# A change to a kernel

A Trainium2 kernel in Tile for eight cores. Each change is traced through the code before it is run; then its result is given, and at the end why.

## The inputs

From the reference program:

~~~python
kernel_name = 'mk_adj_resnorm_d1_adj_r2_4501f5'
~~~

The reference program's inputs, by name, type and shape, before any split over the cores:

~~~text
x: bfloat16 [8192, 128]
adj: bfloat16 [8192, 8192]
L0_gnn_Wq: bfloat16 [128, 128]
L0_gnn_bq: bfloat16 [128]
L0_gnn_Wk: bfloat16 [128, 128]
L0_gnn_bk: bfloat16 [128]
L0_gnn_Wv: bfloat16 [128, 128]
L0_gnn_bv: bfloat16 [128]
L0_gnn_Ws: bfloat16 [128, 128]
L0_gnn_bs: bfloat16 [128]
L0_gnn_Wb: bfloat16 [384, 1]
~~~

## The kernel

This version passes the check below.

~~~python
import math
import concourse.bass as bass
import concourse.tile as tile
from concourse import mybir
BF = mybir.dt.bfloat16
F32 = mybir.dt.float32
ALU = mybir.AluOpType
ACT = mybir.ActivationFunctionType
AX = mybir.AxisListType
N, D, H, C = 8192, 128, 4, 32
R = N // 8
SCALE = 1.0 / math.sqrt(C)
def input_shard_spec():
    return {}
def kernel(tc, ins, outs):
    nc = tc.nc
    out = outs[0]
    pid = nc.partition_id()
    x, adj = ins["x"], ins["adj"]
    x_own = x[:, :].rearrange("(r c) f -> c r f", c=8)[bass.ds(pid, 1)]
    adj_own = adj[:, :].rearrange("(r c) m -> c r m", c=8)[bass.ds(pid, 1)]
    PS = bass.MemoryType.PSUM
    with tc.tile_pool(name="const", bufs=1) as cp, tc.tile_pool(name="work", bufs=3) as wp:
        W = {}
        for k in ("Wq", "Wk", "Wv", "Ws"):
            W[k] = cp.tile([128, 128], BF, name=k)
            nc.scalar.dma_start(out=W[k][:], in_=ins["L0_gnn_" + k][:, :])
        bq = cp.tile([128, 1], BF, name="bq")
        nc.scalar.dma_start(out=bq[:], in_=ins["L0_gnn_bq"][:].rearrange("(p o) -> p o", o=1))
        bv = cp.tile([1, 128], BF, name="bv")
        nc.scalar.dma_start(out=bv[:], in_=ins["L0_gnn_bv"][:].rearrange("(o p) -> o p", o=1))
        bs = cp.tile([1, 128], BF, name="bs")
        nc.scalar.dma_start(out=bs[:], in_=ins["L0_gnn_bs"][:].rearrange("(o p) -> o p", o=1))
        wb = cp.tile([128, 3, 128], BF, name="wb")
        nc.scalar.dma_start(
            out=wb[:], in_=ins["L0_gnn_Wb"][:, :].rearrange("(a f) o -> o a f", a=3).broadcast_to([128, 3, 128])
        )
        xo = cp.tile([128, 8, 128], BF, name="xo")
        nc.scalar.dma_start(out=xo[:], in_=x_own[0].rearrange("(t p) f -> p t f", p=128))
        xT = cp.tile([128, 1, N], BF, name="xT")
        nc.sync.dma_start_transpose(out=xT[:], in_=x[:, :])
        xoT = cp.tile([128, 1, R], BF, name="xoT")
        nc.sync.dma_start_transpose(out=xoT[:], in_=x_own[0])
        ones = cp.tile([1, 128], BF, name="ones")
        nc.vector.memset(ones[:], 1.0)
        ident = cp.tile([128, 128], F32, name="ident")
        iot = cp.tile([128, 128], F32, name="iot")
        nc.gpsimd.iota(iot[:], pattern=[[1, 128]], base=0, channel_multiplier=-1, allow_small_or_imprecise_dtypes=True)
        nc.vector.tensor_scalar(out=ident[:], in0=iot[:], scalar1=0.0, scalar2=None, op0=ALU.is_equal)
        w13 = cp.tile([128, 1, 128], F32, name="w13")
        nc.vector.tensor_tensor(out=w13[:, 0, :], in0=wb[:, 0, :], in1=wb[:, 2, :], op=ALU.add)
        w23 = cp.tile([128, 1, 128], F32, name="w23")
        nc.vector.tensor_tensor(out=w23[:, 0, :], in0=wb[:, 1, :], in1=wb[:, 2, :], op=ALU.subtract)
        kT = cp.tile([128, N], BF, name="kT")
        qT = cp.tile([128, R], BF, name="qT")
        V = cp.tile([128, 64, H, 64], BF, name="V")
        nc.gpsimd.memset(V[:, :, :, 32:64], 1.0)
        outT = cp.tile([128, 2, R], F32, name="outT")
        with tc.tile_pool(name="pre", bufs=3, space=PS) as pp:
            for i in range(R // 512):
                p = pp.tile([128, 512], F32, name="p")
                nc.tensor.matmul(p[:], lhsT=W["Wq"][:], rhs=xoT[:, 0, i * 512 : (i + 1) * 512], start=True, stop=True)
                nc.vector.tensor_scalar(
                    out=qT[:, i * 512 : (i + 1) * 512], in0=p[:], scalar1=bq[:], scalar2=None, op0=ALU.add
                )
            for i in range(N // 512):
                p = pp.tile([128, 512], F32, name="p")
                nc.tensor.matmul(p[:], lhsT=W["Wk"][:], rhs=xT[:, 0, i * 512 : (i + 1) * 512], start=True, stop=True)
                nc.scalar.copy(out=kT[:, i * 512 : (i + 1) * 512], in_=p[:])
                p2 = pp.tile([128, 4, 128], F32, name="p2")
                nc.tensor.matmul(
                    p2[:], lhsT=ones[:], rhs=bv[:].rearrange("p (o f) -> p o f", o=1).broadcast_to([1, 4, 128]), start=True, stop=False
                )
                for j in range(4):
                    b = 4 * i + j
                    nc.tensor.matmul(
                        p2[:, j, :], lhsT=xT[:, 0, b * 128 : (b + 1) * 128], rhs=W["Wv"][:], start=False, stop=j == 3
                    )
                nc.vector.tensor_copy(
                    out=V[:, 4 * i : 4 * i + 4, :, 0:32], in_=p2[:].rearrange("p b (h c) -> p b h c", h=H)
                )
        with tc.tile_pool(name="acc", bufs=1, space=PS) as ap, tc.tile_pool(name="sp", bufs=2, space=PS) as sp, tc.tile_pool(
            name="adjp", bufs=3
        ) as jp, tc.tile_pool(name="ep", bufs=4) as ep:
            acc = [[ap.tile([128, 512], F32, name=f"acc{hp}{hf}") for hf in range(2)] for hp in range(2)]
            for g in range(16):
                at = jp.tile([128, 4, R], BF, name="at")
                nc.sync.dma_start_transpose(out=at[:], in_=adj_own[0][:, g * 512 : (g + 1) * 512])
                mk = jp.tile([128, 4, R], BF, name="mk")
                nc.vector.tensor_scalar(out=mk[:], in0=at[:], scalar1=0.0, scalar2=None, op0=ALU.not_equal)
                for bi in range(4):
                    b = 4 * g + bi
                    for hf in range(2):
                        for hp in range(2):
                            s = sp.tile([128, 2, 512], F32, name="s")
                            for k in range(2):
                                p0 = 32 * (2 * hp + k)
                                nc.tensor.matmul(
                                    s[:, k, :],
                                    lhsT=kT[p0 : p0 + 32, b * 128 : (b + 1) * 128],
                                    rhs=qT[p0 : p0 + 32, hf * 512 : (hf + 1) * 512],
                                    start=True,
                                    stop=True,
                                    tile_position=(p0, 0),
                                )
                            e = ep.tile([128, 2, 512], BF, name="e")
                            nc.scalar.activation(out=e[:], in_=s[:], func=ACT.Exp, scale=SCALE)
                            em = ep.tile([128, 2, 512], BF, name="em")
                            nc.vector.tensor_tensor(
                                out=em[:],
                                in0=e[:],
                                in1=mk[:, bi : bi + 1, hf * 512 : (hf + 1) * 512].broadcast_to([128, 2, 512]),
                                op=ALU.mult,
                            )
                            for k in range(2):
                                nc.tensor.matmul(
                                    acc[hp][hf][64 * k : 64 * k + 64, :],
                                    lhsT=V[:, b, 2 * hp + k, :],
                                    rhs=em[:, k, :],
                                    start=b == 0,
                                    stop=b == 63,
                                    tile_position=(0, 64 * k),
                                )
            for hp in range(2):
                for hf in range(2):
                    eng = nc.vector.tensor_copy if hp else nc.scalar.copy
                    eng(out=outT[:, hp, hf * 512 : (hf + 1) * 512], in_=acc[hp][hf][:])
        with tc.tile_pool(name="fin", bufs=2, space=PS) as fp, tc.tile_pool(name="fs", bufs=1) as fs:
            bsb = fp.tile([128, 8, 128], F32, name="xr_ps", bufs=1)
            for t in range(8):
                nc.tensor.matmul(bsb[:, t, :], lhsT=ones[:], rhs=bs[:], start=True, stop=False)
                nc.tensor.matmul(bsb[:, t, :], lhsT=xoT[:, 0, t * 128 : (t + 1) * 128], rhs=W["Ws"][:], start=False, stop=True)
            xr = fs.tile([128, 8, 128], F32, name="xr")
            nc.scalar.copy(out=xr[:], in_=bsb[:])
            nat = [fp.tile([128, 8, 128], F32, name=f"nat{hp}", bufs=1) for hp in range(2)]
            for t in range(8):
                for hp in range(2):
                    nc.tensor.transpose(out=nat[hp][:, t, :], in_=outT[:, hp, t * 128 : (t + 1) * 128], identity=ident[:])
            den = fs.tile([128, 8, H], F32, name="den")
            o = fs.tile([128, 8, C, H], F32, name="o")
            for hp in range(2):
                d = nat[hp][:].rearrange("p t (k v) -> p t k v", k=2)[:, :, :, 32]
                dz = fs.tile([128, 8, 2], F32, name=f"dz{hp}")
                nc.vector.tensor_scalar(out=dz[:], in0=d, scalar1=0.0, scalar2=None, op0=ALU.is_equal)
                nc.vector.tensor_tensor(out=den[:, :, 2 * hp : 2 * hp + 2], in0=d, in1=dz[:], op=ALU.add)
            rec = fs.tile([128, 8, H], F32, name="rec")
            nc.vector.reciprocal(out=rec[:], in_=den[:])
            for h in range(H):
                hp, k = divmod(h, 2)
                nc.vector.tensor_tensor(
                    out=o[:, :, :, h],
                    in0=nat[hp][:, :, 64 * k : 64 * k + 32],
                    in1=rec[:, :, h : h + 1].broadcast_to([128, 8, C]),
                    op=ALU.mult,
                )
            of = o[:].rearrange("p t c h -> p t (c h)")
            t1 = fs.tile([128, 8, 128], F32, name="t1")
            t2 = fs.tile([128, 8, 128], F32, name="t2")
            nc.vector.tensor_tensor(out=t1[:], in0=of, in1=w13[:].broadcast_to([128, 8, 128]), op=ALU.mult)
            nc.gpsimd.tensor_tensor(out=t2[:], in0=xr[:], in1=w23[:].broadcast_to([128, 8, 128]), op=ALU.mult)
            nc.vector.tensor_tensor(out=t1[:], in0=t1[:], in1=t2[:], op=ALU.add)
            lg = fs.tile([128, 8], F32, name="lg")
            nc.vector.reduce_sum(out=lg[:], in_=t1[:], axis=AX.X)
            beta = fs.tile([128, 8, 1], F32, name="beta")
            nc.scalar.activation(out=beta[:, :, 0], in_=lg[:], func=ACT.Tanh, scale=0.5)
            nc.vector.tensor_scalar(out=beta[:], in0=beta[:], scalar1=0.5, scalar2=0.5, op0=ALU.mult, op1=ALU.add)
            y = fs.tile([128, 8, 128], F32, name="y")
            nc.vector.tensor_tensor(out=y[:], in0=xr[:], in1=of, op=ALU.subtract)
            nc.vector.tensor_tensor(out=y[:], in0=y[:], in1=beta[:].broadcast_to([128, 8, 128]), op=ALU.mult)
            nc.vector.tensor_tensor(out=y[:], in0=y[:], in1=of, op=ALU.add)
            nc.vector.tensor_tensor(out=y[:], in0=y[:], in1=xo[:], op=ALU.add)
            st = fs.tile([128, 8, nc.vector.BN_STATS_DIM], F32, name="st")
            mv = fs.tile([128, 8, nc.vector.BN_AGGR_DIM], F32, name="mv")
            for t in range(8):
                nc.vector.bn_stats(out=st[:, t, :], in_=y[:, t, :])
                nc.vector.bn_aggr(out=mv[:, t, :], in_=st[:, t, :])
            eps = fs.tile([128, 1], F32, name="eps")
            nc.vector.memset(eps[:], 1e-5)
            sd = fs.tile([128, 8], F32, name="sd")
            nc.scalar.activation(out=sd[:], in_=mv[:, :, 1], func=ACT.Sqrt, bias=eps[:])
            rs = fs.tile([128, 8], F32, name="rs")
            nc.vector.reciprocal(out=rs[:], in_=sd[:])
            fin = fs.tile([128, 8, 128], BF, name="fin")
            for t in range(8):
                nc.vector.tensor_scalar(
                    out=fin[:, t, :], in0=y[:, t, :], scalar1=mv[:, t, 0:1], scalar2=rs[:, t : t + 1],
                    op0=ALU.subtract, op1=ALU.mult,
                )
            every = fs.tile([128, 8, 8 * 128], BF, name="every")
            fin2 = fin[:].rearrange("p t f -> p (t f)")
            with tc.collective(replica_groups=[list(range(8))], shared_outs=[every[:]], sems=1) as cc:
                (recv,) = cc.sems
                cc.remote_dma_broadcast_einops(every[:], fin2, remote_sem=recv, repeat="R p f -> S p R f")
                cc.wait_inc(recv, 16, acquire=[every[:]])
            ov = out[:, :].rearrange("(t p r) f -> p r t f", t=8, p=128, r=8)
            for r in range(8):
                eng = nc.sync if r % 2 == 0 else nc.scalar
                eng.dma_start(out=ov[:, r], in_=every[:, r, :].rearrange("p (t f) -> p t f", t=8))
~~~

## The check

Each version is built for the chip and then run in the instruction-level simulator with its race detector on. The run must end, and the outputs must be finite and agree with the reference within bounds. A version can fail by a data race, a semaphore race, a deadlock, NaN or inf, wrong values, a read of memory that it has not written, or a refusal by the build. The simulator fills memory that was never written with NaN and refuses most reads of bytes that still belong to an earlier tile. Tile gives a tile its slot at its first write; tiles of one tag take their slots in the order in which the code first writes them, while other ready work may be reordered; a deadlock over slots is found when the kernel is built.

## Change 1, to the kernel above

~~~diff
--- before.py
+++ after.py
@@ -4,12 +4,22 @@
 from concourse import mybir
 BF = mybir.dt.bfloat16
 F32 = mybir.dt.float32
+I32 = mybir.dt.int32
 ALU = mybir.AluOpType
 ACT = mybir.ActivationFunctionType
 AX = mybir.AxisListType
 N, D, H, C = 8192, 128, 4, 32
 R = N // 8
+RT = 64
 SCALE = 1.0 / math.sqrt(C)
+SAFE = 75.0
+PASSES = [
+    (0, 128, ["D"] * 8),
+    (128, 256, ["D"] * 3 + [(64, 2)] * 5),
+    (384, 256, ["D"] + [(64, 2)] * 2 + [(32, 1)] * 2 + [(64, 4)] * 3),
+    (640, 256, ["D+"] + [(64, 2)] + [(32, 1)] + [(64, 4)] * 5),
+    (896, 128, ["D+"] + [(64, 2)] + [(64, 4)] * 6),
+]
 def input_shard_spec():
     return {}
 def kernel(tc, ins, outs):
@@ -20,15 +30,15 @@
     x_own = x[:, :].rearrange("(r c) f -> c r f", c=8)[bass.ds(pid, 1)]
     adj_own = adj[:, :].rearrange("(r c) m -> c r m", c=8)[bass.ds(pid, 1)]
     PS = bass.MemoryType.PSUM
-    with tc.tile_pool(name="const", bufs=1) as cp, tc.tile_pool(name="work", bufs=3) as wp:
+    with tc.tile_pool(name="const", bufs=1) as cp:
         W = {}
         for k in ("Wq", "Wk", "Wv", "Ws"):
             W[k] = cp.tile([128, 128], BF, name=k)
             nc.scalar.dma_start(out=W[k][:], in_=ins["L0_gnn_" + k][:, :])
         bq = cp.tile([128, 1], BF, name="bq")
         nc.scalar.dma_start(out=bq[:], in_=ins["L0_gnn_bq"][:].rearrange("(p o) -> p o", o=1))
-        bv = cp.tile([1, 128], BF, name="bv")
-        nc.scalar.dma_start(out=bv[:], in_=ins["L0_gnn_bv"][:].rearrange("(o p) -> o p", o=1))
+        bvb = cp.tile([128, 1, 128], BF, name="bvb")
+        nc.scalar.dma_start(out=bvb[:, 0, :], in_=ins["L0_gnn_bv"][:].rearrange("(o p) -> o p", o=1).broadcast_to([128, 128]))
         bs = cp.tile([1, 128], BF, name="bs")
         nc.scalar.dma_start(out=bs[:], in_=ins["L0_gnn_bs"][:].rearrange("(o p) -> o p", o=1))
         wb = cp.tile([128, 3, 128], BF, name="wb")
@@ -37,138 +47,457 @@
         )
         xo = cp.tile([128, 8, 128], BF, name="xo")
         nc.scalar.dma_start(out=xo[:], in_=x_own[0].rearrange("(t p) f -> p t f", p=128))
-        xT = cp.tile([128, 1, N], BF, name="xT")
-        nc.sync.dma_start_transpose(out=xT[:], in_=x[:, :])
         xoT = cp.tile([128, 1, R], BF, name="xoT")
         nc.sync.dma_start_transpose(out=xoT[:], in_=x_own[0])
-        ones = cp.tile([1, 128], BF, name="ones")
-        nc.vector.memset(ones[:], 1.0)
-        ident = cp.tile([128, 128], F32, name="ident")
+        onesr = cp.tile([1, 128], BF, name="onesr")
+        nc.vector.memset(onesr[:], 1.0)
+        onesm = cp.tile([128, 128], BF, name="onesm")
+        nc.vector.memset(onesm[:], 1.0)
         iot = cp.tile([128, 128], F32, name="iot")
         nc.gpsimd.iota(iot[:], pattern=[[1, 128]], base=0, channel_multiplier=-1, allow_small_or_imprecise_dtypes=True)
+        ident = cp.tile([128, 128], F32, name="ident")
         nc.vector.tensor_scalar(out=ident[:], in0=iot[:], scalar1=0.0, scalar2=None, op0=ALU.is_equal)
+        tri = cp.tile([128, 128], BF, name="tri")
+        nc.vector.tensor_scalar(out=tri[:], in0=iot[:], scalar1=0.0, scalar2=None, op0=ALU.is_ge)
+        slots = cp.tile([128, 64, 32], BF, name="slots")
+        nc.gpsimd.iota(slots[:], pattern=[[1, 64], [0, 32]], base=1, channel_multiplier=0, allow_small_or_imprecise_dtypes=True)
         w13 = cp.tile([128, 1, 128], F32, name="w13")
         nc.vector.tensor_tensor(out=w13[:, 0, :], in0=wb[:, 0, :], in1=wb[:, 2, :], op=ALU.add)
         w23 = cp.tile([128, 1, 128], F32, name="w23")
         nc.vector.tensor_tensor(out=w23[:, 0, :], in0=wb[:, 1, :], in1=wb[:, 2, :], op=ALU.subtract)
         kT = cp.tile([128, N], BF, name="kT")
         qT = cp.tile([128, R], BF, name="qT")
-        V = cp.tile([128, 64, H, 64], BF, name="V")
-        nc.gpsimd.memset(V[:, :, :, 32:64], 1.0)
-        outT = cp.tile([128, 2, R], F32, name="outT")
-        with tc.tile_pool(name="pre", bufs=3, space=PS) as pp:
-            for i in range(R // 512):
-                p = pp.tile([128, 512], F32, name="p")
-                nc.tensor.matmul(p[:], lhsT=W["Wq"][:], rhs=xoT[:, 0, i * 512 : (i + 1) * 512], start=True, stop=True)
-                nc.vector.tensor_scalar(
-                    out=qT[:, i * 512 : (i + 1) * 512], in0=p[:], scalar1=bq[:], scalar2=None, op0=ALU.add
-                )
-            for i in range(N // 512):
-                p = pp.tile([128, 512], F32, name="p")
-                nc.tensor.matmul(p[:], lhsT=W["Wk"][:], rhs=xT[:, 0, i * 512 : (i + 1) * 512], start=True, stop=True)
-                nc.scalar.copy(out=kT[:, i * 512 : (i + 1) * 512], in_=p[:])
-                p2 = pp.tile([128, 4, 128], F32, name="p2")
-                nc.tensor.matmul(
-                    p2[:], lhsT=ones[:], rhs=bv[:].rearrange("p (o f) -> p o f", o=1).broadcast_to([1, 4, 128]), start=True, stop=False
-                )
-                for j in range(4):
-                    b = 4 * i + j
-                    nc.tensor.matmul(
-                        p2[:, j, :], lhsT=xT[:, 0, b * 128 : (b + 1) * 128], rhs=W["Wv"][:], start=False, stop=j == 3
-                    )
-                nc.vector.tensor_copy(
-                    out=V[:, 4 * i : 4 * i + 4, :, 0:32], in_=p2[:].rearrange("p b (h c) -> p b h c", h=H)
-                )
-        with tc.tile_pool(name="acc", bufs=1, space=PS) as ap, tc.tile_pool(name="sp", bufs=2, space=PS) as sp, tc.tile_pool(
-            name="adjp", bufs=3
-        ) as jp, tc.tile_pool(name="ep", bufs=4) as ep:
-            acc = [[ap.tile([128, 512], F32, name=f"acc{hp}{hf}") for hf in range(2)] for hp in range(2)]
-            for g in range(16):
-                at = jp.tile([128, 4, R], BF, name="at")
-                nc.sync.dma_start_transpose(out=at[:], in_=adj_own[0][:, g * 512 : (g + 1) * 512])
-                mk = jp.tile([128, 4, R], BF, name="mk")
-                nc.vector.tensor_scalar(out=mk[:], in0=at[:], scalar1=0.0, scalar2=None, op0=ALU.not_equal)
-                for bi in range(4):
-                    b = 4 * g + bi
-                    for hf in range(2):
-                        for hp in range(2):
-                            s = sp.tile([128, 2, 512], F32, name="s")
-                            for k in range(2):
-                                p0 = 32 * (2 * hp + k)
-                                nc.tensor.matmul(
-                                    s[:, k, :],
-                                    lhsT=kT[p0 : p0 + 32, b * 128 : (b + 1) * 128],
-                                    rhs=qT[p0 : p0 + 32, hf * 512 : (hf + 1) * 512],
-                                    start=True,
-                                    stop=True,
-                                    tile_position=(p0, 0),
-                                )
-                            e = ep.tile([128, 2, 512], BF, name="e")
-                            nc.scalar.activation(out=e[:], in_=s[:], func=ACT.Exp, scale=SCALE)
-                            em = ep.tile([128, 2, 512], BF, name="em")
-                            nc.vector.tensor_tensor(
-                                out=em[:],
-                                in0=e[:],
-                                in1=mk[:, bi : bi + 1, hf * 512 : (hf + 1) * 512].broadcast_to([128, 2, 512]),
-                                op=ALU.mult,
-                            )
-                            for k in range(2):
-                                nc.tensor.matmul(
-                                    acc[hp][hf][64 * k : 64 * k + 64, :],
-                                    lhsT=V[:, b, 2 * hp + k, :],
-                                    rhs=em[:, k, :],
-                                    start=b == 0,
-                                    stop=b == 63,
-                                    tile_position=(0, 64 * k),
-                                )
-            for hp in range(2):
-                for hf in range(2):
-                    eng = nc.vector.tensor_copy if hp else nc.scalar.copy
-                    eng(out=outT[:, hp, hf * 512 : (hf + 1) * 512], in_=acc[hp][hf][:])
-        with tc.tile_pool(name="fin", bufs=2, space=PS) as fp, tc.tile_pool(name="fs", bufs=1) as fs:
-            bsb = fp.tile([128, 8, 128], F32, name="xr_ps", bufs=1)
-            for t in range(8):
-                nc.tensor.matmul(bsb[:, t, :], lhsT=ones[:], rhs=bs[:], start=True, stop=False)
-                nc.tensor.matmul(bsb[:, t, :], lhsT=xoT[:, 0, t * 128 : (t + 1) * 128], rhs=W["Ws"][:], start=False, stop=True)
-            xr = fs.tile([128, 8, 128], F32, name="xr")
-            nc.scalar.copy(out=xr[:], in_=bsb[:])
-            nat = [fp.tile([128, 8, 128], F32, name=f"nat{hp}", bufs=1) for hp in range(2)]
-            for t in range(8):
-                for hp in range(2):
-                    nc.tensor.transpose(out=nat[hp][:, t, :], in_=outT[:, hp, t * 128 : (t + 1) * 128], identity=ident[:])
-            den = fs.tile([128, 8, H], F32, name="den")
-            o = fs.tile([128, 8, C, H], F32, name="o")
-            for hp in range(2):
-                d = nat[hp][:].rearrange("p t (k v) -> p t k v", k=2)[:, :, :, 32]
-                dz = fs.tile([128, 8, 2], F32, name=f"dz{hp}")
-                nc.vector.tensor_scalar(out=dz[:], in0=d, scalar1=0.0, scalar2=None, op0=ALU.is_equal)
-                nc.vector.tensor_tensor(out=den[:, :, 2 * hp : 2 * hp + 2], in0=d, in1=dz[:], op=ALU.add)
-            rec = fs.tile([128, 8, H], F32, name="rec")
-            nc.vector.reciprocal(out=rec[:], in_=den[:])
+        V = cp.tile([128, 64, 128], BF, name="V")
+        K = cp.tile([128, 64, 128], BF, name="K")
+        xr = cp.tile([128, 8, 128], F32, name="xr")
+        y = cp.tile([128, 8, 128], F32, name="y")
+        vals = cp.tile([128, 1024], BF, name="vals")
+        lim = cp.tile([128, 1024], BF, name="lim")
+        nc.gpsimd.memset(vals[:], 0.0)
+        nc.gpsimd.memset(lim[:], 0.0)
+        vcol = [0]
+        def epilogue(nat, t0, nt, fs, e2):
+            den = fs.tile([128, nt, 2, 2], F32, name="den")
+            dz = fs.tile([128, nt, 2, 2], F32, name="dz")
+            rec = fs.tile([128, nt, H], F32, name="rec")
+            o = fs.tile([128, nt, C, H], F32, name="o")
+            d = nat.rearrange("p t a (g c) -> p t a g c", g=4)[:, :, :, 2:4, 0]
+            nc.vector.tensor_scalar(out=dz[:], in0=d, scalar1=0.0, scalar2=None, op0=ALU.is_equal)
+            nc.vector.tensor_tensor(out=den[:], in0=d, in1=dz[:], op=ALU.add)
+            nc.vector.reciprocal(out=rec[:], in_=den[:].rearrange("p t a b -> p t (a b)"))
             for h in range(H):
                 hp, k = divmod(h, 2)
                 nc.vector.tensor_tensor(
                     out=o[:, :, :, h],
-                    in0=nat[hp][:, :, 64 * k : 64 * k + 32],
-                    in1=rec[:, :, h : h + 1].broadcast_to([128, 8, C]),
+                    in0=nat[:, :, hp, 32 * k : 32 * k + 32],
+                    in1=rec[:, :, h : h + 1].broadcast_to([128, nt, C]),
                     op=ALU.mult,
                 )
+            nz = fs.tile([128, nt, H], F32, name="nz")
+            e2.tensor_scalar(
+                out=nz[:], in0=dz[:].rearrange("p t a b -> p t (a b)"), scalar1=-1.0, scalar2=1.0, op0=ALU.mult, op1=ALU.add
+            )
             of = o[:].rearrange("p t c h -> p t (c h)")
-            t1 = fs.tile([128, 8, 128], F32, name="t1")
-            t2 = fs.tile([128, 8, 128], F32, name="t2")
-            nc.vector.tensor_tensor(out=t1[:], in0=of, in1=w13[:].broadcast_to([128, 8, 128]), op=ALU.mult)
-            nc.gpsimd.tensor_tensor(out=t2[:], in0=xr[:], in1=w23[:].broadcast_to([128, 8, 128]), op=ALU.mult)
-            nc.vector.tensor_tensor(out=t1[:], in0=t1[:], in1=t2[:], op=ALU.add)
-            lg = fs.tile([128, 8], F32, name="lg")
+            t1 = fs.tile([128, nt, 128], F32, name="t1")
+            t2 = fs.tile([128, nt, 128], F32, name="t2")
+            for t in range(nt):
+                e2.tensor_tensor(
+                    out=t1[:, t, :].rearrange("p (c h) -> p c h", h=H),
+                    in0=bvb[:, 0, :].rearrange("p (h c) -> p c h", h=H),
+                    in1=nz[:, t : t + 1, :].broadcast_to([128, C, H]),
+                    op=ALU.mult,
+                )
+            e2.tensor_tensor(out=of, in0=of, in1=t1[:], op=ALU.add)
+            e2.tensor_tensor(out=t1[:], in0=of, in1=w13[:].broadcast_to([128, nt, 128]), op=ALU.mult)
+            e2.tensor_tensor(out=t2[:], in0=xr[:, t0 : t0 + nt, :], in1=w23[:].broadcast_to([128, nt, 128]), op=ALU.mult)
+            e2.tensor_tensor(out=t1[:], in0=t1[:], in1=t2[:], op=ALU.add)
+            lg = fs.tile([128, nt], F32, name="lg")
             nc.vector.reduce_sum(out=lg[:], in_=t1[:], axis=AX.X)
-            beta = fs.tile([128, 8, 1], F32, name="beta")
+            beta = fs.tile([128, nt, 1], F32, name="beta")
             nc.scalar.activation(out=beta[:, :, 0], in_=lg[:], func=ACT.Tanh, scale=0.5)
-            nc.vector.tensor_scalar(out=beta[:], in0=beta[:], scalar1=0.5, scalar2=0.5, op0=ALU.mult, op1=ALU.add)
-            y = fs.tile([128, 8, 128], F32, name="y")
-            nc.vector.tensor_tensor(out=y[:], in0=xr[:], in1=of, op=ALU.subtract)
-            nc.vector.tensor_tensor(out=y[:], in0=y[:], in1=beta[:].broadcast_to([128, 8, 128]), op=ALU.mult)
-            nc.vector.tensor_tensor(out=y[:], in0=y[:], in1=of, op=ALU.add)
-            nc.vector.tensor_tensor(out=y[:], in0=y[:], in1=xo[:], op=ALU.add)
+            e2.tensor_scalar(out=beta[:], in0=beta[:], scalar1=0.5, scalar2=0.5, op0=ALU.mult, op1=ALU.add)
+            yy = y[:, t0 : t0 + nt, :]
+            e2.tensor_tensor(out=t2[:], in0=xr[:, t0 : t0 + nt, :], in1=of, op=ALU.subtract)
+            e2.tensor_tensor(out=t2[:], in0=t2[:], in1=beta[:].broadcast_to([128, nt, 128]), op=ALU.mult)
+            e2.tensor_tensor(out=t2[:], in0=t2[:], in1=of, op=ALU.add)
+            e2.tensor_tensor(out=yy, in0=t2[:], in1=xo[:, t0 : t0 + nt, :], op=ALU.add)
+        with tc.tile_pool(name="sp", bufs=2, space=PS) as sp, tc.tile_pool(name="kb", bufs=1, space=PS) as kb, tc.tile_pool(
+            name="vb", bufs=1, space=PS
+        ) as vb, tc.tile_pool(name="mb", bufs=1, space=PS) as mb, tc.tile_pool(name="ap", bufs=1, space=PS) as ap, tc.tile_pool(
+            name="adjp", bufs=6
+        ) as jp, tc.tile_pool(name="ep", bufs=4) as ep, tc.tile_pool(name="gp", bufs=2) as gpool, tc.tile_pool(
+            name="fs", bufs=1
+        ) as fs:
+            with tc.tile_pool(name="xp", bufs=1) as xp:
+                xT = xp.tile([128, 1, N], BF, name="xT")
+                for i in range(4):
+                    nc.sync.dma_start_transpose(
+                        out=xT[:, :, i * 2048 : (i + 1) * 2048], in_=x[i * 2048 : (i + 1) * 2048, :]
+                    )
+                for i in range(2):
+                    p = mb.tile([128, 512], F32, name="m")
+                    nc.tensor.matmul(p[:], lhsT=W["Wq"][:], rhs=xoT[:, 0, i * 512 : (i + 1) * 512], start=True, stop=True)
+                    nc.vector.tensor_scalar(
+                        out=qT[:, i * 512 : (i + 1) * 512], in0=p[:], scalar1=bq[:], scalar2=None, op0=ALU.add
+                    )
+                def project(i):
+                    p = kb.tile([128, 512], F32, name="k")
+                    nc.tensor.matmul(p[:], lhsT=W["Wk"][:], rhs=xT[:, 0, i * 512 : (i + 1) * 512], start=True, stop=True)
+                    nc.scalar.copy(out=kT[:, i * 512 : (i + 1) * 512], in_=p[:])
+                    p2 = vb.tile([128, 4, 128], F32, name="v")
+                    for j in range(4):
+                        b = 4 * i + j
+                        nc.tensor.matmul(
+                            p2[:, j, :], lhsT=xT[:, 0, b * 128 : (b + 1) * 128], rhs=W["Wv"][:], start=True, stop=True
+                        )
+                    nc.vector.tensor_copy(out=V[:, 4 * i : 4 * i + 4, :], in_=p2[:])
+                for i in range(16):
+                    project(i)
+                for i in range(4):
+                    nc.sync.dma_start_transpose(
+                        out=K[:, 16 * i : 16 * i + 16, :], in_=kT[:, i * 2048 : (i + 1) * 2048]
+                    )
+                for i in range(2):
+                    p = mb.tile([128, 4, 128], F32, name="m")
+                    for j in range(4):
+                        t = 4 * i + j
+                        nc.tensor.matmul(p[:, j, :], lhsT=onesr[:], rhs=bs[:], start=True, stop=False)
+                        nc.tensor.matmul(
+                            p[:, j, :], lhsT=xoT[:, 0, t * 128 : (t + 1) * 128], rhs=W["Ws"][:], start=False, stop=True
+                        )
+                    nc.scalar.copy(out=xr[:, 4 * i : 4 * i + 4, :], in_=p[:])
+            def load(P, gi):
+                r0, nr, _ = PASSES[P]
+                at = jp.tile([128, 8, 256], BF, name="at")
+                v = at[:].rearrange("p b r -> p (b r)")[:, 0 : 8 * nr].rearrange("p (b r) -> p b r", b=8)
+                nc.sync.dma_start_transpose(out=v, in_=adj_own[0][r0 : r0 + nr, gi * 1024 : (gi + 1) * 1024])
+                return v
+            def dense_mask(at, nb, nr):
+                mk = jp.tile([128, 8, 256], BF, name="mk", bufs=2)
+                v = mk[:].rearrange("p b r -> p (b r)")[:, 0 : 8 * nr].rearrange("p (b r) -> p b r", b=8)
+                nc.vector.tensor_scalar(out=v[:, 0:nb, :], in0=at[:, 0:nb, :], scalar1=0.0, scalar2=None, op0=ALU.not_equal)
+                return v
+            def prep(at, b0, nb, nr, cls):
+                Cs, Ww = cls
+                nk = nr // RT
+                T = nb * nk
+                fi = gpool.tile([128, 32], I32, name="fi")
+                nc.vector.tensor_reduce(
+                    out=fi[:, 0:T].rearrange("p (b k) -> p b k", k=nk),
+                    in_=at[:, b0 : b0 + nb, :].bitcast(I32).rearrange("p b (k w) -> p b k w", k=nk),
+                    axis=AX.X, op=ALU.max, apply_absolute_value=True,
+                )
+                f = gpool.tile([128, 32], BF, name="f")
+                nc.vector.tensor_scalar(out=f[:, 0:T], in0=fi[:, 0:T], scalar1=0, scalar2=None, op0=ALU.not_equal)
+                ps = mb.tile([128, 512], F32, name="m")
+                fw = f[:, 0:T].rearrange("p (w j k) -> p w j k", j=Ww, k=nk)
+                pw = ps[:, 0:T].rearrange("p (w j k) -> p w j k", j=Ww, k=nk)
+                nc.tensor.matmul(ps[:, 0:T], lhsT=tri[:], rhs=f[:, 0:T], start=True, stop=Ww == 1)
+                for j in range(1, Ww):
+                    for i in range(j):
+                        nc.tensor.matmul(
+                            pw[:, :, j, :], lhsT=onesm[:], rhs=fw[:, :, i, :], start=False, stop=j == Ww - 1 and i == j - 1
+                        )
+                c0 = vcol[0]
+                vcol[0] += T
+                assert vcol[0] <= 1024
+                val = vals[:, c0 : c0 + T]
+                nc.gpsimd.memset(lim[:, c0 : c0 + T], float(Cs))
+                nc.vector.tensor_tensor(out=val, in0=ps[:, 0:T], in1=f[:, 0:T], op=ALU.mult)
+                sel = gpool.tile([128, 64, 32], BF, name="sel", bufs=3)
+                sv = sel[:].rearrange("p c t -> p (c t)")[:, 0 : Cs * T].rearrange("p (c t) -> p c t", t=T)
+                nc.vector.tensor_tensor(
+                    out=sv,
+                    in0=slots[:, 0:Cs, 0:T],
+                    in1=val.rearrange("p (o t) -> p o t", o=1).broadcast_to([128, Cs, T]),
+                    op=ALU.is_equal,
+                )
+                return sv
+            def gather_kv(cgs, nk):
+                kp = kb.tile([128, 512], F32, name="k")
+                vp = vb.tile([128, 4, 128], F32, name="v")
+                for ci, (sv, sb, at, ab, gb, cls) in enumerate(cgs):
+                    Cs, Ww = cls
+                    for w in range(128 // Cs):
+                        for j in range(Ww):
+                            bi = w * Ww + j
+                            base = (ci * 128 + w * Cs) * nk
+                            rhs = sv[:, 0:Cs, (sb + bi) * nk : (sb + bi + 1) * nk]
+                            for q in range(4):
+                                nc.tensor.matmul(
+                                    kp[32 * q : 32 * q + 32, base : base + Cs * nk],
+                                    lhsT=K[:, gb + bi, 32 * q : 32 * q + 32],
+                                    rhs=rhs, start=j == 0, stop=j == Ww - 1, tile_position=(0, 32 * q),
+                                )
+                    for k in range(nk):
+                        for j in range(Ww):
+                            for w in range(128 // Cs):
+                                bi = w * Ww + j
+                                for q in range(Cs // 32):
+                                    p0 = w * Cs + 32 * q
+                                    nc.tensor.matmul(
+                                        vp[p0 : p0 + 32, ci * nk + k, :],
+                                        lhsT=sv[:, 32 * q : 32 * q + 32, (sb + bi) * nk + k],
+                                        rhs=V[:, gb + bi, :], start=j == 0, stop=j == Ww - 1, tile_position=(0, p0),
+                                    )
+                ks = gpool.tile([128, 4, 128], BF, name="ks", bufs=4)
+                n = len(cgs)
+                for ci in range(n):
+                    nc.scalar.copy(
+                        out=ks[:, ci * nk : (ci + 1) * nk, :],
+                        in_=kp[:, ci * 128 * nk : (ci + 1) * 128 * nk].rearrange("p (s k) -> p k s", k=nk),
+                    )
+                vs = gpool.tile([128, 4, 128], BF, name="vs", bufs=4)
+                nc.vector.tensor_copy(out=vs[:, 0 : n * nk, :], in_=vp[:, 0 : n * nk, :])
+                return ks, vs
+            def gather_m(sets, nk):
+                mp = mb.tile([128, 512], F32, name="m")
+                msk = ep.tile([128, 512], BF, name="msk", bufs=4)
+                lo, hi = None, None
+                for s, cgs in sets:
+                    for ci, (sv, sb, at, ab, gb, cls) in enumerate(cgs):
+                        Cs, Ww = cls
+                        for k in range(nk):
+                            col = s * 256 + (ci * nk + k) * RT
+                            lo = col if lo is None else lo
+                            hi = col + RT
+                            for j in range(Ww):
+                                for w in range(128 // Cs):
+                                    bi = w * Ww + j
+                                    for q in range(Cs // 32):
+                                        p0 = w * Cs + 32 * q
+                                        nc.tensor.matmul(
+                                            mp[p0 : p0 + 32, col : col + RT],
+                                            lhsT=sv[:, 32 * q : 32 * q + 32, (sb + bi) * nk + k],
+                                            rhs=at[:, ab + bi, k * RT : (k + 1) * RT],
+                                            start=j == 0, stop=j == Ww - 1, tile_position=(0, p0),
+                                        )
+                nc.vector.tensor_scalar(out=msk[:, lo:hi], in0=mp[:, lo:hi], scalar1=0.0, scalar2=None, op0=ALU.not_equal)
+                return msk
+            work = []
+            for P, (r0, nr, classes) in enumerate(PASSES):
+                nk = nr // RT
+                sets = []
+                for gi, cls in enumerate(classes):
+                    if cls == "D" or cls == "D+":
+                        nb = 8 if cls == "D" else 4
+                        step = 256 // nr
+                        for b in range(0, nb, step):
+                            sets.append(("D", gi, b))
+                    cgs = []
+                    if cls == "D+":
+                        cgs = [(gi, 4, 4 * i, (64, 2)) for i in range(1)]
+                    elif cls != "D":
+                        Cs, Ww = cls
+                        per = 128 // Cs * Ww
+                        cgs = [(gi, 0, per * i, cls) for i in range(8 // per)]
+                    for cg in cgs:
+                        if sets and sets[-1][0] == "C" and len(sets[-1][1]) * nk < 4:
+                            sets[-1][1].append(cg)
+                        else:
+                            sets.append(("C", [cg]))
+                ds = [sets[i : i + 2] for i in range(0, len(sets), 2)]
+                for i, d in enumerate(ds):
+                    work.append((P, d, i == 0, i == len(ds) - 1))
+            at_of, mk_of, sel_of = {}, {}, {}
+            seq = []
+            for P, d, _, _ in work:
+                for s in d:
+                    for gi in [s[1]] if s[0] == "D" else [c[0] for c in s[1]]:
+                        if (P, gi) not in seq:
+                            seq.append((P, gi))
+            def get_at(key):
+                if key not in at_of:
+                    at_of[key] = load(*key)
+                return at_of[key]
+            def stage_prep(w):
+                P, d, _, _ = work[w]
+                _, nr, classes = PASSES[P]
+                for s in d:
+                    for gi in [s[1]] if s[0] == "D" else [c[0] for c in s[1]]:
+                        key = (P, gi)
+                        at = get_at(key)
+                        cls = classes[gi]
+                        if cls in ("D", "D+") and key not in mk_of:
+                            mk_of[key] = dense_mask(at, 8 if cls == "D" else 4, nr)
+                        if cls != "D" and key not in sel_of:
+                            b0, nb, c = (4, 4, (64, 2)) if cls == "D+" else (0, 8, cls)
+                            sel_of[key] = (prep(at, b0, nb, nr, c), b0)
+            state = {}
+            def stage_gather(w):
+                P, d, _, _ = work[w]
+                nk = PASSES[P][1] // RT
+                res, comp = [None, None], []
+                for s, st in enumerate(d):
+                    if st[0] == "C":
+                        cgs = []
+                        for gi, b0, off, cls in st[1]:
+                            sv, sb0 = sel_of[(P, gi)]
+                            cgs.append((sv, b0 + off - sb0, at_of[(P, gi)], b0 + off, gi * 8 + b0 + off, cls))
+                        comp.append((s, cgs))
+                        res[s] = gather_kv(cgs, nk)
+                state[w] = [res, gather_m(comp, nk) if comp else None, {}]
+            def stage_scores(w, hp):
+                P, d, _, _ = work[w]
+                r0, nr, _ = PASSES[P]
+                nk = nr // RT
+                res, msk, ems = state[w]
+                s = sp.tile([128, 2, 512], F32, name="s")
+                wid = 256
+                for si, st in enumerate(d):
+                    if st[0] == "D":
+                        for bi in range(256 // nr):
+                            b = st[1] * 8 + st[2] + bi
+                            for k in range(2):
+                                p0 = 32 * (2 * hp + k)
+                                nc.tensor.matmul(
+                                    s[:, k, si * 256 + bi * nr : si * 256 + (bi + 1) * nr],
+                                    lhsT=kT[p0 : p0 + 32, b * 128 : (b + 1) * 128],
+                                    rhs=qT[p0 : p0 + 32, r0 : r0 + nr],
+                                    start=True, stop=True, tile_position=(p0, 0),
+                                )
+                        wid = si * 256 + 256
+                    else:
+                        ks = res[si][0]
+                        n = len(st[1]) * nk
+                        for c in range(n):
+                            for k in range(2):
+                                p0 = 32 * (2 * hp + k)
+                                q0 = r0 + (c % nk) * RT
+                                nc.tensor.matmul(
+                                    s[:, k, si * 256 + c * RT : si * 256 + (c + 1) * RT],
+                                    lhsT=ks[p0 : p0 + 32, c, :],
+                                    rhs=qT[p0 : p0 + 32, q0 : q0 + RT],
+                                    start=True, stop=True, tile_position=(p0, 0),
+                                )
+                        wid = si * 256 + n * RT
+                e = ep.tile([128, 2, 512], BF, name="e")
+                nc.scalar.activation(out=e[:, :, 0:wid], in_=s[:, :, 0:wid], func=ACT.Exp, scale=SCALE)
+                em = ep.tile([128, 2, 512], BF, name="em")
+                parts = []
+                for si, st in enumerate(d):
+                    c0, c1 = si * 256, min(wid, si * 256 + 256)
+                    if st[0] == "D":
+                        m = mk_of[(P, st[1])].rearrange("p b r -> p (b r)")[:, st[2] * nr : st[2] * nr + 256]
+                        parts.append(("D", st[1], st[2] * nr, c0, c1, m))
+                    else:
+                        parts.append(("C", None, None, c0, c1, msk[:, c0:c1]))
+                if len(parts) == 2 and parts[0][0] == parts[1][0]:
+                    a, b = parts
+                    if a[0] == "C":
+                        parts = [("C", None, None, 0, b[4], msk[:, 0 : b[4]])]
+                    elif a[1] == b[1] and a[2] + 256 == b[2]:
+                        m = mk_of[(P, a[1])].rearrange("p b r -> p (b r)")[:, a[2] : a[2] + 512]
+                        parts = [("D", a[1], a[2], 0, 512, m)]
+                for kind, _, _, c0, c1, m in parts:
+                    eng = nc.vector if kind == "D" else nc.gpsimd
+                    eng.tensor_tensor(
+                        out=em[:, :, c0:c1], in0=e[:, :, c0:c1],
+                        in1=m.rearrange("p (o c) -> p o c", o=1).broadcast_to([128, 2, c1 - c0]), op=ALU.mult,
+                    )
+                ems[hp] = em
+            accs = {}
+            def stage_av(w, hp):
+                P, d, first, last = work[w]
+                r0, nr, _ = PASSES[P]
+                nk = nr // RT
+                res, msk, ems = state[w]
+                if first and hp == 0:
+                    accs[P] = ap.tile([128, 2, 256], F32, name="acc")
+                acc = accs[P]
+                em = ems[hp]
+                for si, st in enumerate(d):
+                    segs = []
+                    if st[0] == "D":
+                        for bi in range(256 // nr):
+                            b = st[1] * 8 + st[2] + bi
+                            segs.append((si * 256 + bi * nr, nr, 0, V[:, b, :], True))
+                    else:
+                        vs = res[si][1]
+                        for ci in range(len(st[1])):
+                            for k in range(nk):
+                                segs.append((si * 256 + (ci * nk + k) * RT, RT, k * RT, vs[:, ci * nk + k, :], False))
+                            segs.append((si * 256 + ci * nr, nr, 0, None, True))
+                    beg = first and si == 0
+                    fin = last and si == len(d) - 1
+                    for gi, (c0, n, a0, v, den) in enumerate(segs):
+                        bg = beg and gi == 0
+                        for k in range(2):
+                            h = 2 * hp + k
+                            if v is not None:
+                                nc.tensor.matmul(
+                                    acc[32 * k : 32 * k + 32, hp, a0 : a0 + n], lhsT=v[:, 32 * h : 32 * h + 32],
+                                    rhs=em[:, k, c0 : c0 + n], start=bg, stop=fin, tile_position=(0, 32 * k),
+                                )
+                        if den:
+                            for k in range(2):
+                                nc.tensor.matmul(
+                                    acc[64 + 32 * k : 96 + 32 * k, hp, a0 : a0 + n], lhsT=onesm[:, 0:32],
+                                    rhs=em[:, k, c0 : c0 + n], start=bg, stop=fin, tile_position=(0, 64 + 32 * k),
+                                )
+                if last and hp == 1:
+                    nt = nr // 128
+                    oT = fs.tile([128, 2, 256], F32, name="oT")
+                    nc.vector.tensor_copy(out=oT[:, :, 0:nr], in_=acc[:, :, 0:nr])
+                    nat = mb.tile([128, 2, 2, 128], F32, name="m")
+                    for t in range(nt):
+                        for a in range(2):
+                            nc.tensor.transpose(
+                                out=nat[:, t, a, :], in_=oT[:, a, t * 128 : (t + 1) * 128], identity=ident[:]
+                            )
+                    epilogue(nat[:, 0:nt], r0 // 128, nt, fs, nc.vector if P == len(PASSES) - 1 else nc.gpsimd)
+            PL, GL = 5, 2
+            for key in seq[:4]:
+                get_at(key)
+            for w in range(PL):
+                stage_prep(w)
+            for w in range(GL):
+                stage_gather(w)
+            nW = len(work)
+            for w in range(nW + 1):
+                if w + PL < nW:
+                    stage_prep(w + PL)
+                if w + GL < nW:
+                    stage_gather(w + GL)
+                for hp in range(2):
+                    if w < nW:
+                        stage_scores(w, hp)
+                    if w >= 1:
+                        stage_av(w - 1, hp)
+        with tc.tile_pool(name="gd", bufs=1) as gd, tc.tile_pool(name="gps", bufs=1, space=PS) as gps:
+            km = gd.tile([128, 1], F32, name="km")
+            nc.vector.tensor_reduce(out=km[:], in_=kT[:], axis=AX.X, op=ALU.max, apply_absolute_value=True)
+            qm = gd.tile([128, 1], F32, name="qm")
+            nc.vector.tensor_reduce(out=qm[:], in_=qT[:], axis=AX.X, op=ALU.max, apply_absolute_value=True)
+            qk = gd.tile([128, 4], F32, name="qk")
+            nc.vector.memset(qk[:], 0.0)
+            for h in range(H):
+                nc.vector.tensor_tensor(
+                    out=qk[32 * h : 32 * h + 32, h : h + 1], in0=km[32 * h : 32 * h + 32, :], in1=qm[32 * h : 32 * h + 32, :], op=ALU.mult
+                )
+            ov = gd.tile([128, 1024], BF, name="ov")
+            nc.vector.tensor_tensor(out=ov[:], in0=vals[:], in1=lim[:], op=ALU.is_gt)
+            st4 = gd.tile([128, 8], F32, name="st4")
+            nc.vector.memset(st4[:], 0.0)
+            nc.vector.tensor_copy(out=st4[:, 0:4], in_=qk[:])
+            nc.vector.tensor_reduce(out=st4[:, 4:5], in_=ov[:], axis=AX.X, op=ALU.max)
+            onesf = gd.tile([128, 1], F32, name="onesf")
+            nc.vector.memset(onesf[:], 1.0)
+            bp = gps.tile([1, 8], F32, name="bp")
+            nc.tensor.matmul(bp[:], lhsT=onesf[:], rhs=st4[:], start=True, stop=True)
+            bd = gd.tile([1, 8], F32, name="bd")
+            thr = gd.tile([1, 8], F32, name="thr")
+            nc.vector.memset(thr[:], SAFE / SCALE)
+            nc.vector.memset(thr[:, 4:5], 0.5)
+            nc.vector.tensor_tensor(out=bd[:], in0=bp[:], in1=thr[:], op=ALU.is_le)
+            ok = gd.tile([1, 1], F32, name="ok")
+            nc.vector.tensor_reduce(out=ok[:], in_=bd[:], axis=AX.X, op=ALU.min)
+            oki = gd.tile([1, 1], I32, name="oki")
+            nc.vector.tensor_copy(out=oki[:], in_=ok[:])
+            flag = nc.values_load(oki[0:1, 0:1], min_val=0, max_val=1)
+            with tc.If(flag < 1):
+                exact_rows(tc, nc, adj_own, kT, qT, V, ident, epilogue)
+        with tc.tile_pool(name="fin", bufs=1) as fs:
             st = fs.tile([128, 8, nc.vector.BN_STATS_DIM], F32, name="st")
             mv = fs.tile([128, 8, nc.vector.BN_AGGR_DIM], F32, name="mv")
             for t in range(8):
@@ -196,3 +525,46 @@
             for r in range(8):
                 eng = nc.sync if r % 2 == 0 else nc.scalar
                 eng.dma_start(out=ov[:, r], in_=every[:, r, :].rearrange("p (t f) -> p t f", t=8))
+def exact_rows(tc, nc, adj_own, kT, qT, V, ident, epilogue):
+    PS = bass.MemoryType.PSUM
+    with tc.tile_pool(name="fb", bufs=1) as fb, tc.tile_pool(name="fbp", bufs=2, space=PS) as fp:
+        nat = fb.tile([128, 8, 2, 128], F32, name="natf")
+        with tc.For_i(0, 8, 1) as t:
+            an = fb.tile([128, N], BF, name="an")
+            nc.sync.dma_start(out=an[:], in_=adj_own[0][bass.ds(t * 128, 128), :])
+            neg = fb.tile([128, N], BF, name="neg")
+            nc.vector.tensor_scalar(out=neg[:], in0=an[:], scalar1=0.0, scalar2=-1e30, op0=ALU.is_equal, op1=ALU.mult)
+            nc.vector.tensor_scalar(out=an[:], in0=an[:], scalar1=0.0, scalar2=None, op0=ALU.not_equal)
+            qt = fb.tile([128, 128], BF, name="qt")
+            nc.vector.tensor_copy(out=qt[:], in_=qT[:, bass.ds(t * 128, 128)])
+            for h in range(H):
+                hp, k = divmod(h, 2)
+                sm = fb.tile([128, N], F32, name="sm")
+                for j in range(N // 512):
+                    s = fp.tile([128, 512], F32, name="sf")
+                    nc.tensor.matmul(
+                        s[:], lhsT=qt[32 * h : 32 * h + 32, :], rhs=kT[32 * h : 32 * h + 32, j * 512 : (j + 1) * 512],
+                        start=True, stop=True, tile_position=(32 * h, 0),
+                    )
+                    nc.vector.tensor_tensor(
+                        out=sm[:, j * 512 : (j + 1) * 512], in0=s[:], in1=neg[:, j * 512 : (j + 1) * 512], op=ALU.add
+                    )
+                mx = fb.tile([128, 1], F32, name="mx")
+                nc.vector.tensor_reduce(out=mx[:], in_=sm[:], axis=AX.X, op=ALU.max)
+                nmx = fb.tile([128, 1], F32, name="nmx")
+                nc.vector.tensor_scalar(out=nmx[:], in0=mx[:], scalar1=-1.0, scalar2=None, op0=ALU.mult)
+                nc.vector.tensor_scalar(out=sm[:], in0=sm[:], scalar1=nmx[:], scalar2=None, op0=ALU.add)
+                nc.scalar.activation(out=sm[:], in_=sm[:], func=ACT.Exp, scale=SCALE)
+                nc.vector.tensor_tensor(out=sm[:], in0=sm[:], in1=an[:], op=ALU.mult)
+                acc = fp.tile([128, 32], F32, name="af")
+                for b in range(64):
+                    tp = fp.tile([128, 128], F32, name="tp")
+                    nc.tensor.transpose(out=tp[:], in_=sm[:, b * 128 : (b + 1) * 128], identity=ident[:])
+                    eT = fb.tile([128, 128], BF, name="eT", bufs=2)
+                    nc.scalar.copy(out=eT[:], in_=tp[:])
+                    nc.tensor.matmul(
+                        acc[:], lhsT=eT[:], rhs=V[:, b, 32 * h : 32 * h + 32], start=b == 0, stop=b == 63
+                    )
+                nc.vector.tensor_copy(out=nat[:, bass.ds(t, 1), hp, 32 * k : 32 * k + 32], in_=acc[:].rearrange("p (o c) -> p o c", o=1))
+                nc.vector.tensor_reduce(out=nat[:, bass.ds(t, 1), hp, 64 + 32 * k : 65 + 32 * k], in_=sm[:].rearrange("p (o m) -> p o m", o=1), axis=AX.X, op=ALU.add)
+        epilogue(nat[:], 0, 8, fb, nc.vector)
~~~

### Trace

1. Hunks in order.
 - Constants: I32, RT=64, SAFE and PASSES (five row ranges, with a class per group of 1024 keys).
 - Const pool: `wp` goes; `bv` becomes `bvb`; `onesr`, `onesm`, `tri`, `slots`, `K`, `xr`, `y`, `vals` and `lim` are added; V loses its ones columns.
 - Main body: `epilogue`; pools `sp` (2 bufs), `kb`, `vb`, `mb` and `ap` (PSUM, 1 buf each); `adjp` with 6 bufs; `ep`, `gp`, `fs`; a pipeline of prep, gather, scores and av.
 - Guard: bounds and a flag, then `tc.If` around `exact_rows`.
 - `exact_rows` itself, appended at the end.

2. PSUM space. `s` is [128,2,512] F32, two banks, times 2 bufs = 4. `k`, `v`, `m` and `acc` are one bank each, giving 8 of 8. Tiles are tagged by `name`: the base kernel needs that for `acc{hp}{hf}`. So `p`, `ps`, `mp` and `nat` all share the single "m" slot. The guard runs after those pools close: `bp` takes 1 bank and three tags times 2 take 6, so 7 fit.

3. SBUF space. Const holds `kT`, `V` and `K` at 16 KiB each plus about 24 KiB of smaller tiles, some 72 KiB. `at` takes 6×4, `mk` 2×4, `ep` about 20 and `gp` about 21 KiB, `fs` under 10, `xT` 16. The sum is near 170 KiB, against about 208 usable. It fits.

4. Counting in `vals`. T = nb*nk. P1: 5×32=160. P2: 7×32=224. P3: 16+7×32=240. P4: 8+7×16=120. The total of 744 satisfies `assert vcol[0] <= 1024`.

5. Prep arithmetic. `tri[p,m]` is 1 for m≥p, so `tri` as lhsT yields inclusive ranks. `onesm` adds the earlier blocks of a window. Ranks stay at or below 512 and are compared with slots 1..Cs. BF16 is exact through 256, and larger ranks still exceed Cs. The group opens with one start over 0:T and the rest accumulate, so it is sound.

6. Gather groups. In `vp` and `mp` each quadrant p0 sees j=0 with start, then the later j, before the next start there. In `kp` the j loop closes inside each w. No second start lands in an open group there.

7. Does `acc` keep that rule? It is one bank holding hp=0 in columns 0:256 and hp=1 in 256:512, on the same four quadrants. `bg = beg and gi == 0` does not mention hp. P0's first work item runs `stage_av(0,0)`: start on `acc[0:32,0,0:128]`, then the other segments accumulate. Next, `stage_av(0,1)` issues start on `acc[0:32,1,0:128]`. The Trainium skill's PSUM page says a starting matmul clears the written bits of the whole 2 KiB bank in the quadrants it writes, leaving the data. The second item's hp=0 matmul has start=False, finds clear bits and overwrites. Heads 0 and 1 lose key blocks 0 to 3, in numerator and denominator alike. That would be a wrong-value fault on a chip. The guard tests only bounds and slot counts, so it would not notice this.

8. Does the pipeline hold enough `at` slots? `at` has 6. `stage_prep(w + PL)` with PL=5 precedes `stage_gather(w + GL)` with GL=2 in each trip, so preps for four items (w+2 to w+5) precede the gather of the first of these. A compact group's `at` is read last in `gather_m`.
 - P0: dense only, with `at` read by the mask; nothing is held for a gather.
 - P1 compact part: (64,2) gives per=4, two groups per gi; each nr=256 set holds one group (1×4 is not < 4). Each item is one gi, so 4 tiles are live.
 - P2 tail items: [1],[2],[3],[4],[5,6],[7]. At most 5 are live across the boundary.

9. P3 by hand. "D+" gives four D sets plus one compact set of gi 0. Gi 1 gives two, gi 2 with (32,1) has per=4 and gives two, and gi 3 to 7 give one each. The items, from a, are:
 - a and a+1: dense gi 0
 - a+2: [0,1]
 - a+3: [1,2]
 - a+4: [2,3]
 - a+5: [4,5]
 - a+6: [6,7]

 Trip with gather(a+2), prep(a+5): live 0,1,2,3,4,5, exactly six. After that gather only 0 is free, since 1 is read again in a+3.
 Trip with prep(a+6), gather(a+3): gi 6 takes the slot of 0; gi 7 is a seventh tile while 1,2,3,4,5,6 are all still to be read by gathers.

10. Can the gather run first and free gi 1 or another? Its `mp = mb.tile(..., name="m")` is in the one-slot tag "m". Prep of gi 7 has `ps = mb.tile(..., name="m")`, first written earlier in the code. First writes within a tag follow code order, so `mp` of a+3 comes after `ps` of gi 7. That `ps` needs `f`, which needs `fi`, which reads `at` of gi 7. That `at` needs a slot, and the earliest release is gi 1's, after `mp` of a+3 is written. The chain closes: at(7) → gather_m(a+3) → m slot order → ps(7) → at(7).

11. Is there a way out by reordering other work? Gi 2 is read in a+3 and a+4, gi 3 in a+4, gi 4 and 5 in a+5, gi 6 in a+6. All those gathers use "m" still later. The dense `mk` does not help, since gi 0 is already counted free. `sel` with 3 bufs alone would not close a cycle, since `ps` is released by the `val` multiply before `sel` is written. The `at` count does.

12. P4 repeats it harder: nk=2 puts two groups in a set, so its items are gi {0}, {0,1,2}, {3,4,5,6}, {7}. When gather of P3 [6,7] is due, preps have asked for 6,7 and P4 0 to 6, nine tiles against six.

13. Rest, briefly. `exact_rows` and the guard fill their tiles before reading them. `xT` is released after `project`, with its own pool.

14. Weighing. The slot cycle in P3 follows from counts fixed at build and holds on every schedule that respects the tag order; it is met before any run. The cleared bits in `acc` come second and on a chip would give wrong finite values. The forecast is a deadlock over slots found at build.

Verdict before the run: it deadlocks (chance of passing: 6 in 100).

### Result

The version deadlocked.

~~~text
concourse.bass_interp.DeadlockException: Deadlock detected!
Tile sel_4994 (needed by I-4995, InstTensorTensor from kernel.py::209) is waiting for a slot of tag 'sel' (without tag= or offset=, a tile's tag is its name) of pool 'gp' (bufs=3); all of that tag's slots are held by sel_4547, sel_4810, sel_4910.
Tile at_5282 (needed by I-5283, InstDmaTransposeAnt from kernel.py::173) is waiting for a slot of tag 'at' (without tag= or offset=, a tile's tag is its name) of pool 'adjp' (bufs=6); all of that tag's slots are held by at_4536, at_4800, at_4894, at_4978, at_4996, at_5264.
Tile t2_8021 (needed by I-8025, InstTensorTensor from kernel.py::112) is waiting for a slot of tag 't2' (without tag= or offset=, a tile's tag is its name) of pool 'fs' (bufs=1); all of that tag's slots are held by t2_7638.
If the tiles on a line above must be live at the same time, raise bufs= for their tag or give some of them another tag.
Core 0, ins I-5013, InstTensorTensor from kernel.py::209 deadlocked waiting for instruction I-4995, InstTensorTensor from kernel.py::209 to start in instruction I-5013
Core 0, ins I-5281, InstTensorTensor from kernel.py::209 deadlocked waiting for instruction I-5013, InstTensorTensor from kernel.py::209 to start in instruction I-5281
Core 0, ins I-5285, InstTensorReduce from kernel.py::185 deadlocked waiting for instruction I-5283, InstDmaTransposeAnt from kernel.py::173 to complete in instruction I-5285
Core 0, ins I-5287, InstTensorScalarPtr from kernel.py::191 deadlocked waiting for instruction I-5285, InstTensorReduce from kernel.py::185 to complete in instruction I-5287
Core 0, ins I-5289, InstMatmult from kernel.py::195 deadlocked waiting for instruction I-5287, InstTensorScalarPtr from kernel.py::191 to complete in instruction I-5289
Core 0, ins I-5290, InstMatmult from kernel.py::198 deadlocked waiting for instruction I-5287, InstTensorScalarPtr from kernel.py::191 to complete in instruction I-5290
[cut]
~~~

## Trying a fix

Steps 9 and 10 found it: `at_5282` is P3's gi 7; `at_4536` to `at_5264` are gi 1 to 6. `sel_4994` is gi 4, behind the same gather. Fewer preps must precede each gather. Step 7's second start in `acc` is mended too.

~~~diff
--- before.py
+++ after.py
@@ -174,5 +174,5 @@
                 return v
             def dense_mask(at, nb, nr):
-                mk = jp.tile([128, 8, 256], BF, name="mk", bufs=2)
+                mk = jp.tile([128, 8, 256], BF, name="mk", bufs=3)
                 v = mk[:].rearrange("p b r -> p (b r)")[:, 0 : 8 * nr].rearrange("p (b r) -> p b r", b=8)
                 nc.vector.tensor_scalar(out=v[:, 0:nb, :], in0=at[:, 0:nb, :], scalar1=0.0, scalar2=None, op0=ALU.not_equal)
@@ -205,5 +205,5 @@
                 nc.gpsimd.memset(lim[:, c0 : c0 + T], float(Cs))
                 nc.vector.tensor_tensor(out=val, in0=ps[:, 0:T], in1=f[:, 0:T], op=ALU.mult)
-                sel = gpool.tile([128, 64, 32], BF, name="sel", bufs=3)
+                sel = gpool.tile([128, 64, 32], BF, name="sel", bufs=4)
                 sv = sel[:].rearrange("p c t -> p (c t)")[:, 0 : Cs * T].rearrange("p (c t) -> p c t", t=T)
                 nc.vector.tensor_tensor(
@@ -422,5 +422,5 @@
                     fin = last and si == len(d) - 1
                     for gi, (c0, n, a0, v, den) in enumerate(segs):
-                        bg = beg and gi == 0
+                        bg = beg and gi == 0 and hp == 0
                         for k in range(2):
                             h = 2 * hp + k
@@ -447,5 +447,5 @@
                             )
                     epilogue(nat[:, 0:nt], r0 // 128, nt, fs, nc.vector if P == len(PASSES) - 1 else nc.gpsimd)
-            PL, GL = 5, 2
+            PL, GL = 3, 2
             for key in seq[:4]:
                 get_at(key)
@@ -456,8 +456,8 @@
             nW = len(work)
             for w in range(nW + 1):
+                if w + GL < nW:
+                    stage_gather(w + GL)
                 if w + PL < nW:
                     stage_prep(w + PL)
-                if w + GL < nW:
-                    stage_gather(w + GL)
                 for hp in range(2):
                     if w < nW:
~~~

Gathering w+2 before preparing w+3 leaves at most four compact `at` and `sel` tiles live, in P4's {3,4,5,6}; dense masks need three. The added slots cost 8 KiB on about 170. `vs` still counts on averaging ahead of later copies, which closes no cycle. Heads 2 and 3 now overwrite cleared bits without a start. The untried runtime branch and guard are the main remaining risk. Chance of passing: 66 in 100.

The patched version stopped with an error in the simulator.

~~~text
concourse.bass_interp.WorkerFailure: Worker process crashed during simulation: 1 (exit code 1), 2 (exit code 1), 3 (exit code 1), 4 (exit code 1), 5 (exit code 1), 6 (exit code 1), 7 (exit code 1), 8 (exit code 1)
Worker 1 raised RuntimeError: I-1314: start=False matmul into acc_413 outside an open accumulation group in that PSUM bank (none started, already stopped, or the data belongs to another group): missing start=True?
(The other workers' errors are in this exception's `raised`, and on stderr.)
~~~

### A second try, on top of the first

The slot deadlock no longer shows; the first patch fell short in `acc`, whose starts it mended but not its stops. The message refuses a start=False matmul into `acc_413`, naming "already stopped" among its cases. P0 has nr=128, so a dense set makes two segments, both with a0=0. In its last set, `fin` depends only on `last` and `si`, so the hp=0 matmul of segment 0 stops the group and segment 1 accumulates into it. I-1314 lies about 900 instructions past 413, which likely places it in P0's last item, not at hp=1's first matmul. The compact sets of P1 to P4 repeat the slip over k, and hp=1 follows hp=0's stop. Each quadrant needs one stop, on its final hp=1 matmul: the last V segment for heads, the last segment for denominators.

~~~diff
--- before.py
+++ after.py
@@ -420,5 +420,6 @@
                             segs.append((si * 256 + ci * nr, nr, 0, None, True))
                     beg = first and si == 0
-                    fin = last and si == len(d) - 1
+                    fin = last and si == len(d) - 1 and hp == 1
+                    nv = max(i for i, sg in enumerate(segs) if sg[3] is not None)
                     for gi, (c0, n, a0, v, den) in enumerate(segs):
                         bg = beg and gi == 0 and hp == 0
@@ -428,5 +429,5 @@
                                 nc.tensor.matmul(
                                     acc[32 * k : 32 * k + 32, hp, a0 : a0 + n], lhsT=v[:, 32 * h : 32 * h + 32],
-                                    rhs=em[:, k, c0 : c0 + n], start=bg, stop=fin, tile_position=(0, 32 * k),
+                                    rhs=em[:, k, c0 : c0 + n], start=bg, stop=fin and gi == nv, tile_position=(0, 32 * k),
                                 )
                         if den:
@@ -434,5 +435,5 @@
                                 nc.tensor.matmul(
                                     acc[64 + 32 * k : 96 + 32 * k, hp, a0 : a0 + n], lhsT=onesm[:, 0:32],
-                                    rhs=em[:, k, c0 : c0 + n], start=bg, stop=fin, tile_position=(0, 64 + 32 * k),
+                                    rhs=em[:, k, c0 : c0 + n], start=bg, stop=fin and gi == len(segs) - 1, tile_position=(0, 64 + 32 * k),
                                 )
                 if last and hp == 1:
~~~

Each of the four quadrants of `acc` now gets one start at hp=0 and one stop at hp=1, with every other segment between them. The base kernel's `p2` likewise stops on one part and is read whole. No tile or slot is added. The risks left are the order of the two hp streams, which share no bytes, and the epilogue, the guard and the runtime branch, whose results no run has yet shown. Chance of passing: 68 in 100.

The patched version passed the check.

The run confirms slots and `acc` flags together, no hunk alone, and nothing on a chip, where the patched version was not run. The slot edits cure the deadlock, giving up two items of lookahead. The first try's "Fewer preps must precede each gather" is too strong: enough `at` slots would also break the traced chain. Its "dense masks need three" is not borne out either: with two slots and the longer lookahead, the message lists no `mk` as waiting. The last edit moves only stops, which have no observable effect on trn2, so it only quiets the check.

## Why change 1 failed

First writes of one tag follow code order, by the stated check, so a gather cannot pass a prep written before it once both use "m". The base kernel read each `at` only for its mask, in the same trip.

In this kernel the simulator refuses a start=False matmul after its group's stop. The base kernel gave each half of an `acc` tile, one per `k`, one start at `b == 0` and one stop at `b == 63`. The Trainium skill's PSUM page gives the stop flag no observable effect.

On a chip. The build stops while the instructions are being ordered, so no program exists and nothing reaches a chip.

The trace in hindsight. The forecast of a deadlock over slots was right, and the deciding steps 8 to 10 hold. Step 3's smaller const tiles add up to about 27 KiB rather than 24, so const is some 75 KiB; its sum near 170 KiB and its conclusion stand. Step 12's nine tiles against six recounts correctly. Step 11's view that `sel` alone closes no cycle was not run alone: the message lists `sel` as waiting too, and the patched version changes both the order and the `sel` count. Step 7 found the second start in `acc` but not the early stops, which the run after the first try likely met in P0's last item. The second start was never run by itself; the patched version has one start and one stop in each quadrant.

To carry over. When a software pipeline prepares several items before gathering the first, count the live tiles per tag at each trip, above all where items carry several groups, and check whether the gather that frees a slot shares a one-slot tag with preps written earlier in the code. Where several streams accumulate in one PSUM bank, check the first start and the last stop in each quadrant too.
